# A change to a kernel

A Trainium2 kernel in raw Bass. Each change is traced through the code before it is run; then its result is given, and at the end why.

## The inputs

From the reference program:

~~~python
kernel_name = 'mk_decoder_preln_d2_seqx_r8_962f89'
~~~

The reference program's inputs, by name, type and shape:

~~~text
x: float32 [16, 64, 128]
ctx_1024: float32 [16, 64, 128]
mask_Bx1x1xS2_fk0: float32 [16, 1, 1, 64]
L0_attn_Wq: float32 [128, 128]
L0_attn_Wk: float32 [32, 128]
L0_attn_Wv: float32 [32, 128]
L0_attn_Wp: float32 [128, 128]
L0_attn_q_gain: float32 [16]
L0_xattn_Wq: float32 [128, 128]
L0_xattn_bq: float32 [128]
L0_xattn_Wk: float32 [128, 128]
L0_xattn_bk: float32 [128]
L0_xattn_Wv: float32 [128, 128]
L0_xattn_bv: float32 [128]
L0_xattn_Wo: float32 [128, 128]
L0_xattn_bo: float32 [128]
L0_ffn_gate_w: float32 [128, 8]
L0_ffn_w1: float32 [8, 128, 512]
L0_ffn_w2: float32 [8, 512, 128]
L0_ffn_w3: float32 [8, 128, 512]
L1_attn_Wqk_w: float32 [256, 128]
L1_attn_Wqk_b: float32 [256]
L1_attn_Wv_w: float32 [128, 128]
L1_attn_Wv_b: float32 [128]
L1_attn_Wn_w: float32 [16, 128]
L1_attn_Wn_b: float32 [16]
L1_attn_Wo_w: float32 [128, 128]
L1_attn_Wo_b: float32 [128]
L1_ffn_w1: float32 [128, 512]
L1_ffn_b1: float32 [512]
L1_ffn_w2: float32 [512, 128]
L1_ffn_b2: float32 [128]
~~~

## The kernel

This version passes the check below. Parts that the changes do not touch are left out, as marked.

~~~python
from contextlib import ExitStack
import numpy as np
import concourse.bass as bass
from concourse import mybir
F32 = mybir.dt.float32
BF16 = mybir.dt.bfloat16
I32 = mybir.dt.int32
ALU = mybir.AluOpType
ACT = mybir.ActivationFunctionType
X = mybir.AxisListType.X
P = 128
D = 128
BATCH, SEQ = 16, 64
NT = BATCH * SEQ // P
NQ = NT // 2
H, HD, NG, NR = 16, 8, 4, 4
E, F, FC = 8, 512, 4
# ... lines 18 to 23 stand in the diff
OW = H * AUG
FIX = 256.0
# ... lines 26 to 28 left out
SIZE = (4, 4)
# ... lines 30 to 40 left out
JOBS = [(j[0], int(j[1])) for j in (
    "A0 A1 A3 A2 A4 B0 B1 B3 B2 A7 A6 A5 B4 B7 B5 B6 D0 D2 D1 D3 D4 D5 D7 D6").split()]
# ... lines 43 to 49 stand in the diff
    'rotB': -30, 'route': -300, 'rstd': -100, 'scat': -30, 'scores': 30, 'shift': -10, 'sim': 300, 'stats': -30,
    'take': -100, 'text': 30, 'textin': 30, 'tk': 30, 'tkin': -300, 'tn': -30, 'tnT': -300, 'tnin': -30,
# ... lines 52 to 62 stand in the diff
    def add(name, i, engine, cost, after, bank=None, emptied_by=()):
        st[name, i] = (engine, cost, [a for a in after if a and a[1] >= 0], bank, emptied_by)
    where = {j: n for n, j in enumerate(JOBS)}
    a_jobs, d_jobs = ([n for n, (L, _) in enumerate(JOBS) if L == k] for k in "AD")
    for n, (L, t) in enumerate(JOBS):
        def before(name, n=n):
            return name, n - DEEP
        A, masked = L == "A", L != "D"
# ... lines 71 to 75 left out
        add("front", n, "vector", 1.68 if A else 0.38, [("rstd", n), before("xT"), k >= 4 and ("rotB", a_jobs[k - 4])])
        add("xT", n, "tensor", 0.1, [("front", n), before("proj"), before("projv")], "Mp", [("xTin", n)])
# ... lines 78 to 88 stand in the diff
            add("proj", n, "tensor", 0.45 if L == "B" else 0.9, [("xTin", n), filled], "Qp", [("take", n)])
        if L == "D":
# ... lines 91 to 103 left out
        add("values", n, "tensor", 1.92, [("exps" if masked else "shift", n), L == "D" and ("add", n), A and ("qkvout", n),
                                          L == "B" and ("tvin", t // 2), before("yT")], "Op", [("norm", n)])
# ... lines 106 to 113 left out
    for i in range(4):
        add("tk", i, "tensor", 1.6, [("textin", i // 2 * 2), ("textin", i // 2 * 2 + 1), ("params", 0)], f"FU{i % 2}", [("tkin", i)])
# ... lines 116 to 122 stand in the diff
        add("text", i, "tensor", 0.25, [], "Mp", [("textin", i)])
        add("textin", i, "scalar", 0.42, [("text", i)])
# ... lines 125 to 127 left out
    for q in range(NQ):
# ... lines 129 to 133 left out
        add("logits", q, "tensor", 0.4, [("pTin", q)], "Mp", [("lgcopy", q)])
        add("lgcopy", q, "vector", 0.2, [("logits", q), ("mults", GROUP[2 * q] - 1)])
# ... lines 136 to 145 stand in the diff
        add("gath", i, "pool", 1.0, [("Y", u) for u in range(UNITS) if UNIT[u][0] == GROUP[i // 2]])
    for t in range(NT):
# ... lines 148 to 157 left out
        add("gu", u, "tensor", 0.88, [("xgTin", u // 2), ("W", u // 2)], f"FU{u % 2}", [("gate", u)])
# ... lines 159 to 163 left out
    for p in range(NQ):
# ... lines 165 to 173 left out
        add("got", p, "tensor", 0.45, [("pickin", p)], "Op", [("gadd", p)])
# ... lines 175 to 177 left out
        add("zT", p, "tensor", 0.22, [("znorm", p)], "Qp", [("zTin", p)])
        add("zTin", p, "scalar", 0.42, [("zT", p), ("sim", p)])
# ... lines 180 to 191 stand in the diff
            turn_of[name, i] = name, last[name]
        last[name] = i
# ... lines 194 to 196 left out
def plan():
    st, turn_of = stages()
    followers, path = {}, {}
    for s, (_, _, after, _, _) in st.items():
# ... lines 201 to 213 left out
    order = {e: [] for e in engines}
    ready = {e: [] for e in engines}
    missing = {s: len(st[s][2]) for s in st}
# ... lines 217 to 224 stand in the diff
            empties.setdefault(r, []).append(s)
    def banks(s):
        return ("FU0", "FU1") if st[s][3] == "FU" else (st[s][3],)
    events = [(t, 1, ()) for t in free_at.values()]
    while events:
        now = min(e[0] for e in events)
        for event in sorted(e for e in events if e[0] == now):
            events.remove(event)
            s = event[2]
            if not s:
                continue
# ... lines 236 to 241 stand in the diff
                    ready[st[f][0]].append(f)
# ... lines 243 to 253 stand in the diff
                order[e].append(s)
                waiting.discard(s)
# ... lines 256 to 262 left out
def build(nc, d, out):
    ctx = ExitStack()
    with ctx:
        def sb(name, shape, dt=F32):
            return ctx.enter_context(nc.sbuf_tensor(name, shape, dt))
        def sem(name):
            return ctx.enter_context(nc.semaphore(name))
# ... lines 270 to 278 left out
        text = sb("text", [P, NT, D])
# ... lines 280 to 283 left out
        ident, emask = const(P), const(4)
        causalT, causal_add, causalT_add = const(64), const(64), const(64)
        rope_c, rope_s = const(20, HD), const(20, HD)
        iota8, iota64 = const(E), const(64)
        before_tok, ebase, ltri = const(P), const(E), const(E, E)
        params_a = sb("params_a", [P, d["params_a"].shape[1]])
        param = carve(params_a)
        w_qkv, w_p, gain = param(192), param(D), param(20)
        params = sb("params", [P, d["params"].shape[1]])
# ... lines 293 to 299 left out
        f_w1, f_b1, f_w2, f_b2 = param(F), param(FC), param(FC, D), param(D)
        wbuf = sb("wbuf", [P, WB, WROW])
        identb = sb("identb", [P, P], BF16)
        causal_b, causalT_b = sb("causal_b", [P, 64], BF16), sb("causalT_b", [P, 64], BF16)
# ... lines 304 to 306 left out
        before_b = sb("before_b", [P, P], BF16)
        tern = sb("tern", [P, 320], BF16)
        tq = sb("tq", [P, 320])
        wabs = sb("wabs", [P, 4])
        alphas = sb("alphas", [P, 4])
        inv_alphas = sb("inv_alphas", [P, 4])
        alpha20 = sb("alpha20", [P, 20])
        cgain, sgain = sb("cgain", [P, 20, HD]), sb("sgain", [P, 20, HD])
        e20, ginv = sb("e20", [P, 20]), sb("ginv", [P, 4, 1])
        mask_row = sb("mask_row", [1, NT * P + P])
        shared = sb("keyT", [P, 8 * NT * P])
# ... lines 318 to 322 left out
        rstd = sb("rstd", [P, NT])
        norms, xnorm = sb("norms", [P, NT]), sb("xnorm", [P, NT])
        text_sum = sb("text_sum", [P, NT])
# ... lines 326 to 336 left out
        rms = sb("rms", [P, 2, 2, 20])
# ... lines 338 to 377 left out
        base, hot, kept, zz, chosen = (by_group(n, lambda n, _: [P, 2, n, E]) for n in ("base", "hot", "kept", "zz", "chosen"))
        thr, zsum, slot_f = (by_group(n, lambda n, _: [P, 2, n]) for n in ("thr", "zsum", "slot_f"))
        mult = by_group("mult", lambda n, _: [P, 2, n], shared=False)
        slot, home = (by_group(n, lambda n, _: [P, 2, n], I32, shared=False) for n in ("slot", "home"))
        tied, absl, place = (by_group(n, lambda n, _: [P, n, E]) for n in ("tied", "absl", "place"))
# ... lines 383 to 390 left out
        xzT = sb("xzT", [P, 2, P])
        sim, sim2 = sb("sim", [P, 2, 64]), sb("sim2", [P, 2, 64])
# ... lines 393 to 399 stand in the diff
        quarter = sb("quarter", [P, 1])
        Sp = ctx.enter_context(nc.psum_tensor("Sp", [P, 1024], F32))
        FU = ctx.enter_context(nc.psum_tensor("FU", [P, 2, 512], F32))
        Qp = ctx.enter_context(nc.psum_tensor("Qp", [P, 512], F32))
        Op = ctx.enter_context(nc.psum_tensor("Op", [P, 512], F32))
        Mp = ctx.enter_context(nc.psum_tensor("Mp", [P, 512], F32))
        AC = ctx.enter_context(nc.psum_tensor("AC", [P, 512], F32))
        dma_x, dma_text, dma_const, dma_param_a, dma_param = (sem(n) for n in (
            "x_loaded", "text_loaded", "consts_loaded", "params_a_loaded", "params_loaded"))
        w_loaded, xg_loaded, y_stored = ([sem(f"{n}{i}") for i in range(WB)] for n in ("w_loaded", "xg_loaded", "y_stored"))
# ... lines 410 to 417 stand in the diff
        text_mm, text_in, tn_mm, tn_in = sem("text_mm"), sem("text_in"), sem("tn_mm"), sem("tn_in")
        S = {n: sem("S_" + n) for n in (
            "var_ready rstd_ready xn_ready xT_mm xT_in proj_mm projv_mm turn_mm took scores_mm shifted maxT_mm q_shifted again_mm "
            "exps_ready pv_mm normed quantised yT_mm yT_in out_mm x_updated biased qkv_in rms_ready rms_in rotated added n_in").split()}
# ... lines 422 to 428 stand in the diff
        def nth(n, kinds):
            return sum(k in kinds for k in kind[:n])
# ... lines 431 to 435 left out
        def _(sp):
            sp.dma_start(params_a[:, :], d["params_a"]).then_inc(dma_param_a, 16)
            sp.dma_start(text[:, :, :], d["ctx"].rearrange("(t p) n -> p t n", p=P)).then_inc(dma_text, 16)
# ... lines 439 to 444 stand in the diff
            def weights_in(u):
                g, j = UNIT[u]
                sp.wait_ge(C["tab_ready"], g + 1)
                if u >= WB:
                    sp.wait_ge(C["down_mm"], u - WB + 1)
                row = sp.value_load(tab[g][0:1, 0, j:j + 1], min_val=0, max_val=(E - 1) * P)
                sp.dma_start(wbuf[:, u % WB, :], d["w"][bass.ds(row, P), :]).then_inc(w_loaded[u % WB], 16)
            def rows_in(u):
                g, j = UNIT[u]
                sp.wait_ge(C["tab_ready"], g + 1)
                sp.wait_ge(scattered[g], 16 * 2 * SIZE[g])
                if u >= WB:
                    sp.wait_ge(C["xgT_mm"], u - WB + 1)
                row = sp.value_load(tab[g][0:1, 1, j:j + 1], min_val=0, max_val=E * REGION - P)
                sp.dma_start(xg[:, u % WB, :], d["xg"][g][bass.ds(row, P), :]).then_inc(xg_loaded[u % WB], 16)
# ... lines 460 to 463 left out
            pieces = dict(W=weights_in, X=rows_in, Y=rows_out)
# ... lines 465 to 472 left out
        def _(pool):
# ... lines 474 to 485 left out
            def unit_h(u):
# ... lines 487 to 490 left out
            def rstd_one(n):
# ... lines 492 to 494 left out
            def add_out_bias(n):
                t = tile[n]
                pool.wait_ge(dma_param, 16)
                pool.wait_ge(S["xn_ready"], n + 1)
                nc.gpsimd.tensor_tensor(x[:, t, :], x[:, t, :], b_out[kind[n]], ALU.add).then_inc(S["biased"], 1)
            def scatter(i):
# ... lines 501 to 503 left out
                pool.wait_ge(C["xn_ready"], t // 2 + 1)
                pool.wait_ge(cleared, 16 * NGRP)
                nc.gpsimd.indirect_dma_start(d["xg"][g], bass.IndirectOffsetOnAxis(slot[g][:, k, t - FIRST[g]:t - FIRST[g] + 1], 0),
                                             xall[:, t, :], None).then_inc(scattered[g], 16)
            def gather(i):
# ... lines 509 to 511 left out
                for b in range(WB):
                    pool.wait_ge(y_stored[b], 16 * len(range(b, UNITS_END[g], WB)))
# ... lines 514 to 528 stand in the diff
                power(rms[:, i % 2, 1, :], rms[:, i % 2, 0, :], minus_half).then_inc(S["rms_in"], 1)
            def text_norms(_):
                pool.wait_ge(tsum_ready, 1)
                power(norms[:, :], text_sum[:, :], half_).then_inc(tnorm_ready, 1)
            def rstd_experts(q):
                tt = slice(2 * q, 2 * q + 2)
                pool.wait_ge(C["var_ready"], q + 1)
                power(rstd[:, tt], powed[:, 0, tt], minus_half).then_inc(C["rstd_ready"], 1)
            def powers_match(p):
                tt = slice(2 * p, 2 * p + 2)
                pool.wait_ge(G["var_ready"], p + 1)
                power(rstd[:, tt], powed[:, 0, tt], minus_half)
                power(xnorm[:, tt], powed[:, 1, tt], half_).then_inc(G["powers_ready"], 1)
            def rstd_last(p):
# ... lines 543 to 549 stand in the diff
        @block.tensor
        def _(pe):
            mm, tr = nc.tensor.matmul, nc.tensor.transpose
            reader = {}
            def fill(bank, *readers):
# ... lines 555 to 566 stand in the diff
                    pe.wait_ge(w_loaded[u % WB], 16 * (u // WB + 1))
# ... lines 568 to 583 left out
            def turn_rows(u):
                pe.wait_ge(xg_loaded[u % WB], 16 * (u // WB + 1))
                fill("Mp", (C["xgT_in"], u + 1))
                tr(Mp[:, 0:P], xg[:, u % WB, :], ident).then_inc(C["xgT_mm"], 1)
# ... lines 588 to 594 stand in the diff
                    mm(Mp[:, s_ * E:n], ones_b[:, :], hot_b[g][:, 0:n - s_ * E], start=False, stop=s_ == SIZE[g] - 1,
# ... lines 596 to 600 left out
            def turn_x(n):
                fill("Mp", (S["xT_in"], n + 1))
                pe.wait_ge(S["xn_ready"], n + 1)
# ... lines 604 to 607 left out
                ins.then_inc(S["xT_mm"], 1)
            def project(n):
                L, b = kind[n], n % DEEP
# ... lines 611 to 617 stand in the diff
                fill("Qp", (S["took"], n + 1))
# ... lines 619 to 626 left out
            def project_values(n):
                fill("Mp", (S["added"], nth(n, "D") + 1))
                pe.wait_ge(S["xT_in"], n + 1)
                mm(Mp[:, 0:D + H], xnT[:, n % DEEP, :], w_v["D"], start=True, stop=True).then_inc(S["projv_mm"], 1)
# ... lines 631 to 647 left out
            def turn(n):
# ... lines 649 to 685 left out
            def scores(n):
                L = kind[n]
# ... lines 688 to 793 left out
            def turn_last(p):
                pe.wait_ge(Z["xn_ready"], p + 1)
                turn_two(Qp, "Qp", xz, Z["xT_mm"], (Z["xT_in"], p + 1))
            def hidden(k):
                def piece(p):
                    bank, name = ((Qp, "Qp"), (Mp, "Mp"))[k]
                    fill(name, (Z["h_in"], 2 * p + k + 1))
                    pe.wait_ge(Z["xT_in"], p + 1)
                    for i in range(2):
                        c = 2 * k + i
                        ins = mm(bank[:, 256 * i:256 * i + 256], f_w1[:, c * P:c * P + P],
                                 xzT[:, :, :].rearrange("p t n -> p (t n)"), start=True, stop=True)
                    ins.then_inc(Z["h_mm"], 1)
# ... lines 807 to 823 stand in the diff
                          gu=gate_up, down=down, gT=turn_match, sim=similarity, pickT=turn_pick,
                          got=get_rows, zT=turn_last, zh0=hidden(0), zh1=hidden(1), zout=last_out)
# ... lines 826 to 828 left out
        def _(act):
# ... lines 830 to 851 left out
            def qkv_out(n):
# ... lines 853 to 860 left out
                nc.scalar.activation(vtok[:, i % 4, :, 0:HD], Mp[:, 160:192].rearrange("p (g c) -> p g c", c=HD), ACT.Copy,
                                     scale=gav[:, i % 4, :]).then_inc(S["qkv_in"], 1)
# ... lines 863 to 939 left out
            def match_turned(p):
                act.wait_ge(G["xT_mm"], p + 1)
                if p:
                    act.wait_ge(Z["h_mm"], 2 * p)
                copy_two(xzT[:, :, :], Qp).then_inc(G["xT_in"], 1)
            def pick_turned(p):
# ... lines 946 to 948 left out
                copy_two(pickT[:, :, :], Qp).then_inc(G["pickT_in"], 1)
            def last_turned(p):
                act.wait_ge(Z["xT_mm"], p + 1)
                act.wait_ge(G["sim_mm"], p + 1)
                copy_two(xzT[:, :, :], Qp).then_inc(Z["xT_in"], 1)
            def hidden_out(k):
                def piece(p):
                    act.wait_ge(Z["h_mm"], 2 * p + k + 1)
# ... lines 957 to 981 stand in the diff
        def _(dve):
            v = nc.vector
            count = [0]
            def link(ins):
                count[0] += 1
                ins.then_inc(step, 1)
                dve.wait_ge(step, count[0])
# ... lines 989 to 1005 left out
            parts = ((0, 128), (128, 160), (160, 192))
# ... lines 1007 to 1009 left out
            v.tensor_reduce(wabs[:, 3:4], w_p, X, ALU.add, apply_absolute_value=True).then_inc(wabs_ready, 1)
            def job_stats(n):
# ... lines 1012 to 1016 left out
                moments([t]).then_inc(S["var_ready"], 1)
# ... lines 1018 to 1053 stand in the diff
                if n >= DEEP:
                    dve.wait_ge(S["xT_mm"], n - DEEP + 1)
                if L == "A":
# ... lines 1057 to 1061 left out
                    ins.then_inc(S["xn_ready"], 1)
                else:
                    normalise(xn[:, b, :], t).then_inc(S["xn_ready"], 1)
# ... lines 1065 to 1099 left out
                v.tensor_tensor(vn[:, n % DEEP, :], Mp[:, 0:D + H], b_v["D"], ALU.add).then_inc(S["added"], 1)
# ... lines 1101 to 1160 left out
                    v.tensor_tensor(x[:, t, :], x[:, t, :], (AC if OUT_BANK[L] == "AC" else Op)[:, 0:D], ALU.add)\
                        .then_inc(S["x_updated"], 1)
            def two(t0):
                return x[:, t0:t0 + 2, :].rearrange("p t n -> p (t n)")
            def both(g, a):
                return a.unsqueeze(1).to_broadcast([P, 2, SIZE[g], E])
# ... lines 1167 to 1175 left out
            def route(g):
# ... lines 1177 to 1179 left out
                lg = base[g][:, 0, :, :]
# ... lines 1181 to 1185 left out
            def slots(g):
# ... lines 1187 to 1194 left out
            def table(g):
# ... lines 1196 to 1206 left out
                link(v.tensor_tensor(nth_of[g][:, :], steps, nth_of[g][:, :], ALU.subtract))
                v.tensor_copy(tab[g][:, 0, :], expert[g][:, :])
# ... lines 1209 to 1215 stand in the diff
                link(v.tensor_tensor(place[g][:, :, :], place[g][:, :, :], shift_of[:, :].unsqueeze(1).to_broadcast([P, SIZE[g], E]), ALU.add))
# ... lines 1217 to 1232 stand in the diff
                link(v.tensor_reduce(zsum[g][:, :, :], zz[g][:, :, :, :], X, ALU.add))
                link(v.reciprocal(zsum[g][:, :, :], zsum[g][:, :, :]))
                v.tensor_scalar(mult[g][:, :, :], zsum[g][:, :, :], 0.5, None, ALU.mult).then_inc(C["mult_ready"], 1)
            def combine(t):
# ... lines 1237 to 1243 left out
            def gate(u):
# ... lines 1245 to 1263 left out
                ins.then_inc(G["pick_ready"], 1)
            def nodes(p, k):
# ... lines 1266 to 1309 stand in the diff
                for j in range(2):
                    ins = v.tensor_scalar(xz[:, j, :], text[:, 2 * i + j, :], norms[:, 2 * i + j:2 * i + j + 1], None, ALU.mult)
                ins.then_inc(tn_ready, 1)
            def experts_stats(q):
                dve.wait_ge(S["x_updated"], max(job("B", 2 * q), job("B", 2 * q + 1)) + 1)
                moments([2 * q, 2 * q + 1]).then_inc(C["var_ready"], 1)
            def experts_norm(q):
                dve.wait_ge(C["rstd_ready"], q + 1)
                for t in (2 * q, 2 * q + 1):
                    ins = normalise(xall[:, t, :], t)
                ins.then_inc(C["xn_ready"], 1)
# ... lines 1321 to 1325 left out
            def match_stats(p):
# ... lines 1327 to 1330 left out
            def match_norm(p):
# ... lines 1332 to 1343 left out
                ins.then_inc(G["xn_ready"], 1)
            def add_rows(p):
                dve.wait_ge(G["got_mm"], p + 1)
                v.tensor_tensor(two(2 * p), two(2 * p), Op[:, 0:256], ALU.add).then_inc(G["x_updated"], 1)
                dve.wait_ge(G["x_updated"], p + 1)
                moments([2 * p, 2 * p + 1]).then_inc(Z["var_ready"], 1)
            def last_norm(p):
                dve.wait_ge(Z["rstd_ready"], p + 1)
                dve.wait_ge(G["xT_mm"], p + 1)
                for i in range(2):
                    ins = normalise(xz[:, i, :], 2 * p + i)
                ins.then_inc(Z["xn_ready"], 1)
            pieces = dict(stats=job_stats, front=front, rotA=rotate_a, rotB=rotate_b, add=add_bias, shift=shift, qadd=shift_queries,
# ... lines 1357 to 1363 stand in the diff
            for stage, i in order["vector"]:
                pieces[stage](i)
def layout(a):
    f = np.float32
    order = np.array([4 * (h % 4) + h // 4 for h in range(H)])
    place = np.array([8 * r + 4 * c + e for c in range(2) for r in range(2) for e in range(4)])
    def heads(m, axis, order=order):
        shape = m.shape[:axis] + (H, HD) + m.shape[axis + 1:]
        return np.take(m.reshape(shape), order, axis).reshape(m.shape)
    def slots(m, fill=0.0):
# ... lines 1374 to 1381 left out
    keep = np.arange(64)[None, :] <= at[:, None]
# ... lines 1383 to 1386 left out
    rope_c = np.broadcast_to(np.concatenate([c, c], 1)[:, None], (P, 20, HD))
    rope_s = np.broadcast_to(np.concatenate([s, -s], 1)[:, None], (P, 20, HD))
# ... lines 1389 to 1393 left out
    w_qkv = np.concatenate([heads(a["L0_attn_Wq"].T, 1, order[place]), a["L0_attn_Wk"].T, a["L0_attn_Wv"].T], 1)
    gain = np.concatenate([a["L0_attn_q_gain"][order[place]], np.ones(4, f)])
# ... lines 1396 to 1402 left out
    def split(c):
        return np.stack([np.where(emask[:, e:e + 1] > 0, c, f(0)) for e in range(4)], 2)
    params = [slots(a[n + "Wq"]), slots(a[n + "Wk"]), a[n + "Wv"], a[n + "Wo"]]
# ... lines 1406 to 1437 left out
~~~

## The check

Each version is built for the chip and then run in the instruction-level simulator with its race detector on. The run must end, and the outputs must be finite and agree with the reference within bounds. A version can fail by a data race, a semaphore race, a deadlock, NaN or inf, wrong values, a read of memory that it has not written, or a refusal by the build. The simulator fills memory that was never written with NaN and refuses most reads of bytes that still belong to an earlier tile. The race detector takes semaphore waits and drains, with what follows from them, as order. Queue order serves between TensorE's matmuls and transposes, except in the row-tile case below; on another engine it does not order a compute instruction's write after an earlier compute instruction's read, whatever the distance. It also counts as data races, when nothing orders them, two engines on one PSUM bank and 32-partition quadrant, reads included; two matmuls from different row tiles of one tiling mode into one bank and quadrant; and two Pool instructions in which different Q7 cores both read or both write the same 16 partitions, the cores being counted from each operand's start partition. A wait on an engine's compute instruction covers its earlier compute instructions. Most reads of SBUF or PSUM bytes last written under another tensor's name are refused, padding included.

## Change 1, to the kernel above

~~~diff
--- before.py
+++ after.py
@@ -18,6 +18,8 @@
 SCALE = float(1.0 / np.sqrt(np.float32(HD)))
 MASKED = -1.0e30
 MAGIC = 1.5 * 2.0 ** 23
+GRID256 = 1.5 * 2.0 ** 15
+GRID64 = 1.5 * 2.0 ** 17
 LN_EPS = 1e-5
 RMS_EPS = float(np.finfo(np.float32).eps)
 AUG = HD + 1
@@ -43,7 +45,7 @@
 URGENCY = {
     'W': 10, 'X': -100, 'Y': -100, 'add': 10, 'best': -100, 'bias': 30, 'blend0': -10, 'comb': -30,
     'down': -300, 'exps': 10, 'finish': 300, 'front': -10, 'gT': -100, 'gTin': -100, 'gadd': -300, 'gate': 100,
-    'gath': 100, 'gelu': -300, 'gnorm': 300, 'got': 100, 'gpow': 30, 'gstats': -30, 'gu': -30, 'h': 300,
+    'gath': 100, 'gelu0': -300, 'gelu1': -300, 'gnorm': 300, 'got': 100, 'gpow': 30, 'gstats': -30, 'gu': -30, 'h': 300,
     'ha0': 100, 'ha1': 10, 'lgcopy': -30, 'logits': 300, 'maxT': 300, 'mix': -100, 'mults': -300, 'nexp': -10,
     'norm': 300, 'out': 10, 'pT': 30, 'pTin': -10, 'pad': 100, 'params': -30, 'pickT': 30, 'pickin': 30,
     'proj': 10, 'projv': 300, 'prstd': -100, 'pstats': -300, 'qadd': 30, 'qkvout': 100, 'rank': 30, 'rotA': 10,
@@ -52,11 +54,14 @@
     'tnorm2': 30, 'tp0': 30, 'tp1': 10, 'tpin0': -10, 'tpin1': 10, 'tv': 10, 'tvin': 10, 'update': 300,
     'values': -300, 'xT': 30, 'xTin': -30, 'xgT': 10, 'xgTin': -300, 'yT': 100, 'yTin': -30, 'yq': -300,
     'ysave': -300, 'zT': -30, 'zTin': -30, 'zh0': -100, 'zh1': 10, 'znorm': 30, 'zout': -30, 'zpow': -30,}
-LANDING = {'scat': 2.5, 'gath': 2.6, 'W': 4.6, 'X': 2.0, 'Y': 2.8}
+LANDING = {'scat': 3.0, 'gath': 2.8, 'W': 5.0, 'X': 2.6, 'Y': 4.2}
 AHEAD = 3
 LATENCY = {"tensor": 0.26, "scalar": 0.12, "vector": 0.08, "pool": 0.06, "sp": 0.05}
-WARM = 0.23
+WARM = 0.18
+PACE = 0.42
+REST = 1.5
 SPARE = ("FU0", "FU1", "AC", "Qp", "Mp", "Op", "Sp")
+START = {"vector": 10.3, "scalar": 6.0, "tensor": 9.3, "pool": 8.0, "sp": 14.0}
 OUT_BANK = {"A": "AC", "B": "AC", "D": "Op"}
 def stages():
     st = {}
@@ -78,11 +83,11 @@
         add("xTin", n, "scalar", 0.32, [("xT", n), before("proj"), before("projv")])
         filled = n > 0 and ("turn" if JOBS[n - 1][0] == "A" else "proj", n - 1)
         if A:
-            add("proj", n, "tensor", 0.1, [("xTin", n), k >= 4 and ("values", a_jobs[k - 4])], "Mp", [("qkvout", n)])
+            add("proj", n, "tensor", 0.1, [("xTin", n), ("tern", 0), k >= 4 and ("values", a_jobs[k - 4])], "Mp", [("qkvout", n)])
             add("qkvout", n, "scalar", 0.72, [("proj", n), k >= 2 and ("rotB", a_jobs[k - 2])])
             add("rotA", n, "vector", 0.57, [("qkvout", n)])
             add("rms", n, "pool", 3.58, [("rotA", n)])
-            add("rotB", n, "vector", 1.43, [("rms", n), k >= 2 and ("turn", a_jobs[k - 2])])
+            add("rotB", n, "vector", 1.43, [("rms", n), ("gains", 0), k >= 2 and ("turn", a_jobs[k - 2])])
             add("turn", n, "tensor", 0.35, [("rotB", n), filled], "Qp", [("take", n)])
         else:
             add("bias", n, "pool", 0.45, [("front", n), ("params", 0)])
@@ -116,7 +121,10 @@
         add("tkin", i, "scalar", 2.84, [("tk", i)])
         add("tv", i, "tensor", 0.45, [("textin", i), ("params", 0)], "Mp", [("tvin", i)])
         add("tvin", i, "vector", 0.45, [("tv", i)])
-    add("params", 0, "vector", 0.2, [("front", where["A", 1])])
+    add("tern", 0, "vector", 1.6, [])
+    add("gains", 0, "vector", 0.75, [])
+    add("params", 0, "vector", 0.2, [("front", a_jobs[2])])
+    add("tsum", 0, "vector", 2.55, [])
     add("tnorm", 0, "pool", 1.75, [("tsum", 0)])
     add("tnorm2", 0, "vector", 0.45, [("tnorm", 0)])
     for i in range(NQ):
@@ -136,10 +144,12 @@
     for g in range(NGRP):
         add("route", g, "vector", 2.7, [("lgcopy", (FIRST[g] + SIZE[g]) // 2 - 1), ("rank", g - 1)])
         add("rank", g, "tensor", 0.3, [("route", g)], "Mp", [("slots", g)])
-        add("slots", g, "vector", 1.6, [("rank", g)])
-        add("table", g, "vector", 2.3, [("slots", g)])
-        add("spread", g, "vector", 3.6, [("table", g)])
-        add("zexp", g, "scalar", 0.3, [("spread", g)])
+        add("slots", g, "vector", 1.1, [("rank", g)])
+        add("table", g, "vector", 2.9, [("slots", g)])
+        add("home", g, "vector", 1.7, [("table", g)])
+        add("near", g, "vector", 1.2, [("home", g)])
+        add("kept", g, "vector", 1.6, [("near", g)])
+        add("zexp", g, "scalar", 0.3, [("kept", g)])
         add("mults", g, "vector", 0.95, [("zexp", g)])
     for i in range(2 * NT):
         add("scat", i, "pool", 1.0, [("slots", GROUP[i // 2]), ("pnorm", i // 4)])
@@ -180,12 +190,11 @@
         for k in range(2):
             add(f"zh{k}", p, "tensor", 0.8, [("zTin", p), k == 1 and ("zh0", p)], ("Qp", "Mp")[k], [(f"ha{k}", p)])
             add(f"ha{k}", p, "scalar", 0.88, [(f"zh{k}", p), (f"nodes{k}", p - 1), *((("again", n) for n in range(len(JOBS))) if p == 0 else ()), k == 1 and ("ha0", p)])
-            add(f"nodes{k}", p, "vector", 2.1, [(f"ha{k}", p), (f"blend{k}", p - 1), k == 1 and ("nodes0", p)])
-            add(f"blend{k}", p, "vector", (0.92, 3.1)[k], [(("mix", "gelu")[k], p), ("zout", p - 1)])
-        add("mix", p, "pool", 4.1, [("gelu", p)])
-        add("gelu", p, "scalar", 3.3, [("nodes0", p), ("nodes1", p), ("blend1", p - 1), ("blend0", p - 1)])
+            add(f"nodes{k}", p, "vector", 1.6, [(f"ha{k}", p), (f"blend{k}", p - 1), ("nodes0", p) if k else ("nodes1", p - 1)])
+            add(f"blend{k}", p, "vector", 2.5, [(f"gelu{k}", p), ("zout", p - 1)])
+            add(f"gelu{k}", p, "scalar", (1.9, 1.25)[k], [(f"nodes{k}", p), (f"blend{k}", p - 1), ("gelu0", p) if k else ("gelu1", p - 1)])
         add("zout", p, "tensor", 1.85, [("blend0", p), ("blend1", p)], "Mp", [("finish", p)])
-        add("finish", p, "vector", 1.57, [("zout", p)])
+        add("finish", p, "vector", 1.2, [("zout", p)])
     last, turn_of = {}, {}
     for name, i in sorted(st):
         if name in last:
@@ -217,8 +226,8 @@
     for s in st:
         if not missing[s]:
             ready[st[s][0]].append(s)
-    free_at = {"vector": 12.0, "scalar": 6.0, "tensor": 13.0, "pool": 9.0, "sp": 9.0}
-    full, empties = {}, {}
+    free_at = dict(START)
+    full, freed, empties, fill_at = {}, {}, {}, 0.0
     waiting = set(turn_of.values()) | set(turn_of)
     for s, (_, _, _, bank, emptied_by) in st.items():
         for r in emptied_by:
@@ -236,6 +245,7 @@
             for filler in empties.get(s, ()):
                 for bank in banks(filler):
                     full[bank] -= 1
+                    freed[bank] = now
             for f in followers.get(s, ()):
                 missing[f] -= 1
                 if not missing[f]:
@@ -243,11 +253,17 @@
         for e in engines:
             can = [s for s in ready[e] if not any(full.get(k) for k in banks(s)) and turn_of.get(s) not in waiting] if free_at[e] <= now else []
             if e == "tensor" and not can and free_at[e] <= now and any(ev[2] for ev in events):
-                spare = [k for k, name in enumerate(SPARE) if not full.get(name)]
-                if spare:
-                    order[e].append(("keep_warm", spare[0]))
-                    free_at[e] = now + WARM
-                    events.append((free_at[e], 1, ()))
+                if now < fill_at:
+                    if (fill_at, 1, ()) not in events:
+                        events.append((fill_at, 1, ()))
+                    continue
+                rested = [(freed.get(name, 0.0), k) for k, name in enumerate(SPARE) if not full.get(name)]
+                if not rested or min(rested)[0] > now - REST:
+                    continue
+                order[e].append(("keep_warm", min(rested)[1]))
+                free_at[e] = now + WARM
+                fill_at = now + PACE
+                events.append((free_at[e], 1, ()))
             if can:
                 s = max(can, key=lambda c: (urgency[c], c))
                 ready[e].remove(s)
@@ -393,7 +409,7 @@
         best = [sb(f"best{i}", [P, 2]) for i in range(2)]
         pick = sb("pick", [P, 2, P])
         pickT = sb("pickT", [P, 2, P])
-        ha, hi_, hn, g0, g1, hd = (shared[:, 1024 * i:1024 * i + 1024].rearrange("p (k n) -> p k n", k=2) for i in range(6))
+        ha, hi_, hn, g0, g1 = (shared[:, 1024 * i:1024 * i + 1024].rearrange("p (k n) -> p k n", k=2) for i in range(5))
         fo = sb("fo", [P, 2 * D])
         hq = sb("hq", [P, FC, 256])
         b1x = sb("b1x", [P, FC])
@@ -410,8 +426,8 @@
         scattered = [sem(f"scattered{g}") for g in range(NGRP)]
         gathered = [sem(f"gathered{t}") for t in range(NT)]
         stored = sem("stored")
-        before_ready, cleared = sem("before_ready"), sem("cleared")
-        presets, step, pool_step = sem("presets_done"), sem("dve_step"), sem("pool_step")
+        tables_ready, alphas_ready, cleared = sem("tables_ready"), sem("alphas_ready"), sem("cleared")
+        presets, step = sem("presets_done"), sem("dve_step")
         wabs_ready, alpha_mm, tern_ready = sem("wabs_ready"), sem("alpha_mm"), sem("tern_ready")
         tsum_ready, tnorm_ready, tn_ready = sem("tsum_ready"), sem("tnorm_ready"), sem("tn_ready")
         mask_loaded, tk_mm, tk_in, tv_mm, tv_in = (sem(n) for n in ("mask_loaded", "tk_mm", "tk_in", "tv_mm", "tv_in"))
@@ -422,7 +438,8 @@
         C = {n: sem("C_" + n) for n in "var_ready rstd_ready xn_ready xT_mm xT_in logits_mm lg_in hot_ready rank_mm rank_took slot_ready "
              "tab_ready home_ready z_ready zexp_ready mult_ready xgT_mm xgT_in gu_mm u_in gated h_ready down_mm y_saved x_updated".split()}
         G = {n: sem("G_" + n) for n in "var_ready powers_ready xn_ready xT_mm xT_in sim_mm pick_ready pickT_mm pickT_in got_mm x_updated".split()}
-        Z = {n: sem("Z_" + n) for n in "b1_ready var_ready rstd_ready xn_ready xT_mm xT_in h_mm h_in node_ready f_ready gelu_ready mixed hq_ready out_mm fin".split()}
+        Z = {n: sem("Z_" + n) for n in "b1_ready var_ready rstd_ready xn_ready xT_mm xT_in h_mm h_in node_ready f_ready gelu_ready out_mm fin".split()}
+        Z["hq_ready"] = [sem(f"Z_hq_ready{k}") for k in range(2)]
         kind = [L for L, _ in JOBS]
         tile = [t for _, t in JOBS]
         order = plan()
@@ -439,6 +456,7 @@
             sp.dma_start(params[:, :], d["params"]).then_inc(dma_param, 16)
             sp.dma_start(mask_row[:, :], d["mask"]).then_inc(mask_loaded, 16)
             sp.wait_ge(presets, PRESETS)
+            sp.wait_ge(dma_param, 16)
             for g in range(NGRP):
                 sp.dma_start(d["xg"][g].rearrange("(p c r) n -> p c (r n)", p=P, c=2 * max(SIZE)),
                              zeros[:, :].unsqueeze(1).to_broadcast([P, 2 * max(SIZE), 512])).then_inc(cleared, 16)
@@ -514,15 +532,6 @@
                 nc.gpsimd.indirect_dma_start(yr[:, t, k, :], None, d["yg"][g],
                                              bass.IndirectOffsetOnAxis(home[g][:, k, t - FIRST[g]:t - FIRST[g] + 1], 0))\
                     .then_inc(gathered[t], 16)
-            def mix(p):
-                a, b = g0[:, 0, :], g1[:, 0, :]
-                pool.wait_ge(Z["gelu_ready"], 2 * p + 1)
-                pool.wait_ge(Z["f_ready"], 2 * p + 1)
-                nc.gpsimd.tensor_tensor(b, b, a, ALU.subtract).then_inc(pool_step, 1)
-                pool.wait_ge(pool_step, 2 * p + 1)
-                nc.gpsimd.tensor_tensor(b, b, hi_[:, 0, :], ALU.mult).then_inc(pool_step, 1)
-                pool.wait_ge(pool_step, 2 * p + 2)
-                nc.gpsimd.tensor_tensor(b, b, a, ALU.add).then_inc(Z["mixed"], 1)
             def rms_power(n):
                 i = nth(n, "A")
                 pool.wait_ge(S["rms_ready"], i + 1)
@@ -543,7 +552,7 @@
                 tt = slice(2 * p, 2 * p + 2)
                 pool.wait_ge(Z["var_ready"], p + 1)
                 power(rstd[:, tt], powed[:, 0, tt], minus_half).then_inc(Z["rstd_ready"], 1)
-            pieces = dict(h=unit_h, bias=add_out_bias, scat=scatter, gath=gather, mix=mix, rstd=rstd_one, rms=rms_power, tnorm=text_norms, prstd=rstd_experts, gpow=powers_match,
+            pieces = dict(h=unit_h, bias=add_out_bias, scat=scatter, gath=gather, rstd=rstd_one, rms=rms_power, tnorm=text_norms, prstd=rstd_experts, gpow=powers_match,
                           zpow=rstd_last)
             for stage, i in order["pool"]:
                 pieces[stage](i)
@@ -555,12 +564,12 @@
                 for r in reader.get(bank, ()):
                     pe.wait_ge(*r)
                 reader[bank] = readers
-            pe.wait_ge(dma_const, 16)
             pe.wait_ge(presets, PRESETS)
             pe.wait_ge(wabs_ready, 4)
-            fill("Mp", (tern_ready, 2))
+            fill("Mp", (alphas_ready, 1))
             mm(Mp[:, 0:4], ones[:, :], wabs[:, :], start=True, stop=True).then_inc(alpha_mm, 1)
-            pe.wait_ge(tern_ready, 2)
+            pe.wait_ge(dma_const, 16)
+            pe.wait_ge(tables_ready, 1)
             def gate_up(v):
                 u, half = divmod(v, 2)
                 if half == 0:
@@ -588,7 +597,6 @@
             def rank(g):
                 fill("Mp", (C["rank_took"], g + 1))
                 pe.wait_ge(C["hot_ready"], g + 1)
-                pe.wait_ge(before_ready, 1)
                 n = SIZE[g] * E
                 mm(Mp[:, 0:n], before_b[:, :], hot_b[g][:, :], start=True, stop=False, skip_group_check=True)
                 for s_ in range(1, SIZE[g]):
@@ -611,7 +619,7 @@
                 pe.wait_ge(S["xT_in"], n + 1)
                 if L == "A":
                     if n == 0:
-                        pe.wait_ge(tern_ready, 3)
+                        pe.wait_ge(tern_ready, 1)
                     fill("Mp", (S["qkv_in"], nth(n, "A") + 1))
                     mm(Mp[:, 0:192], xintT[:, b, :], tern[:, 0:192], start=True, stop=True).then_inc(S["proj_mm"], 1)
                     return
@@ -807,17 +815,18 @@
                 return piece
             def last_out(p):
                 fill("Mp", (Z["fin"], p + 1))
-                pe.wait_ge(Z["hq_ready"], 2 * p + 2)
+                for k in range(2):
+                    pe.wait_ge(Z["hq_ready"][k], p + 1)
                 for i in range(2):
                     for c in range(FC):
                         ins = mm(Mp[:, P * i:P * i + P], hq[:, c, P * i:P * i + P], f_w2[:, c, :],
                                  start=(c == 0), stop=(c == FC - 1))
                 ins.then_inc(Z["out_mm"], 1)
             def keep_warm(k):
-                bank = {"FU0": FU[:, 0, :], "FU1": FU[:, 1, :], "AC": AC[:, :], "Qp": Qp[:, :], "Mp": Mp[:, :], "Op": Op[:, :],
-                        "Sp": Sp[:, 0:512]}[SPARE[k]]
+                bank = {"FU0": FU[:, 0, 0:384], "FU1": FU[:, 1, 0:384], "AC": AC[:, 0:384], "Qp": Qp[:, 0:384], "Mp": Mp[:, 0:384],
+                        "Op": Op[:, 0:384], "Sp": Sp[:, 0:384]}[SPARE[k]]
                 fill(SPARE[k])
-                mm(bank, identb[:, :], causal_b[:, :].unsqueeze(1).to_broadcast([P, 8, 64]), start=True, stop=True)
+                mm(bank, identb[:, :], causal_b[:, :].unsqueeze(1).to_broadcast([P, 6, 64]), start=True, stop=True)
             pieces = dict(keep_warm=keep_warm, xT=turn_x, proj=project, turn=turn, scores=scores, maxT=turn_max,
                           again=scores_again, projv=project_values, tk=text_keys, tv=text_values, values=values, yT=turn_y, out=project_out,
                           text=turn_text, tnT=turn_tnorm, pT=turn_quarter, logits=logits, xgT=turn_rows, rank=rank,
@@ -957,25 +966,26 @@
                     act.wait_ge(Z["b1_ready"], 1)
                     act.wait_ge(S["again_mm"], 2 * NT)
                     if p:
-                        act.wait_ge(Z["node_ready"], 2 * p + k - 1)
+                        act.wait_ge(Z["f_ready"], 2 * p + k - 1)
                     for i in range(2):
                         ins = nc.scalar.activation(ha[:, k, 256 * i:256 * i + 256], (Qp, Mp)[k][:, 256 * i:256 * i + 256],
-                                                   ACT.Identity, bias=b1x[:, 2 * k + i:2 * k + i + 1], scale=FIX)
+                                                   ACT.Identity, bias=b1x[:, 2 * k + i:2 * k + i + 1], scale=FIX / 64)
                     ins.then_inc(Z["h_in"], 1)
                 return piece
-            def gelus(p):
-                for k in range(2):
+            def gelus(k):
+                def piece(p):
                     act.wait_ge(Z["node_ready"], 2 * p + k + 1)
                     if p:
-                        act.wait_ge(Z["hq_ready"], 2 * p)
+                        act.wait_ge(Z["hq_ready"][k], p)
                     nc.scalar.activation(g0[:, k, :], hn[:, k, :], ACT.Gelu, scale=0.25)
                     nc.scalar.activation(g1[:, k, :], hn[:, k, :], ACT.Gelu, bias=quarter[:, :], scale=0.25)\
                         .then_inc(Z["gelu_ready"], 1)
+                return piece
             pieces = dict(xTin=x_turned, qkvout=qkv_out, take=take, exps=exps, nexp=decay, tkin=text_keys_in,
                           yTin=y_turned,
                           textin=text_turned, tnin=tnorm_turned, pTin=quarter_turned, zexp=route_exps,
                           xgTin=rows_turned, uo=unit_out, ysave=save_rows, gTin=match_turned, pickin=pick_turned,
-                          zTin=last_turned, ha0=hidden_out(0), ha1=hidden_out(1), gelu=gelus)
+                          zTin=last_turned, ha0=hidden_out(0), ha1=hidden_out(1), gelu0=gelus(0), gelu1=gelus(1))
             for stage, i in order["scalar"]:
                 pieces[stage](i)
         @block.vector
@@ -1018,36 +1028,40 @@
             dve.wait_ge(dma_x, 16)
             for n in range(AHEAD):
                 job_stats(n)
-            dve.wait_ge(dma_text, 16)
-            link(v.tensor_tensor(hq[:, :, :].rearrange("p c n -> p (c n)"), text[:, :, :].rearrange("p t n -> p (t n)"),
-                                 text[:, :, :].rearrange("p t n -> p (t n)"), ALU.mult))
-            v.tensor_reduce(text_sum[:, :], hq[:, :, :].rearrange("p c (a n) -> p (c a) n", n=D), X, ALU.add)\
-                .then_inc(tsum_ready, 1)
-            dve.wait_ge(dma_const, 16)
-            v.tensor_copy(identb[:, :], ident).then_inc(tern_ready, 1)
-            v.tensor_copy(before_b[:, :], before_tok).then_inc(before_ready, 1)
-            v.tensor_copy(causalT_b[:, :], causalT_add)
-            link(v.tensor_copy(causal_b[:, :], causal_add))
-            link(v.tensor_tensor(cgain[:, :, :], rope_c, gain.unsqueeze(2).to_broadcast([P, 20, HD]), ALU.mult))
-            link(v.tensor_tensor(sgain[:, :, :], rope_s, gain.unsqueeze(2).to_broadcast([P, 20, HD]), ALU.mult))
             dve.wait_ge(alpha_mm, 1)
             for i, n in enumerate((128, 32, 32, 128)):
                 ins = v.tensor_scalar(alphas[:, i:i + 1], Mp[:, i:i + 1], 1.0 / (n * D), 1e-8, ALU.mult, ALU.max)
-            ins.then_inc(tern_ready, 1)
+            ins.then_inc(alphas_ready, 1)
+            dve.wait_ge(alphas_ready, 1)
             link(v.memset(alpha20[:, :], 1.0))
             link(v.tensor_scalar(alpha20[:, 0:16], alpha20[:, 0:16], alphas[:, 0:1], None, ALU.mult))
             link(v.tensor_scalar(alpha20[:, 16:20], alpha20[:, 16:20], alphas[:, 1:2], None, ALU.mult))
-            link(v.reciprocal(inv_alphas[:, :], alphas[:, :]))
+            v.reciprocal(inv_alphas[:, :], alphas[:, :])
             link(v.reciprocal(e20[:, :], alpha20[:, :]))
             link(v.tensor_tensor(e20[:, :], e20[:, :], e20[:, :], ALU.mult))
             link(v.tensor_scalar(e20[:, :], e20[:, :], RMS_EPS, None, ALU.mult))
-            for i, (a, b) in enumerate(parts + ((192, 320),)):
-                src = w_qkv[:, a:b] if i < 3 else w_p
-                ins = v.tensor_scalar(tq[:, a:b], src, inv_alphas[:, i:i + 1], 1.0, ALU.mult, ALU.min)
-            link(ins)
-            link(v.tensor_scalar(tq[:, :], tq[:, :], -1.0, MAGIC, ALU.max, ALU.add))
-            v.tensor_scalar(tern[:, :], tq[:, :], MAGIC, None, ALU.subtract).then_inc(tern_ready, 1)
+            dve.wait_ge(dma_const, 16)
+            v.tensor_copy(identb[:, :], ident)
+            v.tensor_copy(before_b[:, :], before_tok)
+            v.tensor_copy(causalT_b[:, :], causalT_add)
+            v.tensor_copy(causal_b[:, :], causal_add).then_inc(tables_ready, 1)
             dve.wait_ge(presets, PRESETS)
+            def ternary(_):
+                for i, (a, b) in enumerate(parts + ((192, 320),)):
+                    src = w_qkv[:, a:b] if i < 3 else w_p
+                    ins = v.tensor_scalar(tq[:, a:b], src, inv_alphas[:, i:i + 1], 1.0, ALU.mult, ALU.min)
+                link(ins)
+                link(v.tensor_scalar(tq[:, :], tq[:, :], -1.0, MAGIC, ALU.max, ALU.add))
+                v.tensor_scalar(tern[:, :], tq[:, :], MAGIC, None, ALU.subtract).then_inc(tern_ready, 1)
+            def gains(_):
+                v.tensor_tensor(cgain[:, :, :], rope_c, gain.unsqueeze(2).to_broadcast([P, 20, HD]), ALU.mult)
+                link(v.tensor_tensor(sgain[:, :, :], rope_s, gain.unsqueeze(2).to_broadcast([P, 20, HD]), ALU.mult))
+            def text_sums(_):
+                dve.wait_ge(dma_text, 16)
+                link(v.tensor_tensor(hq[:, :, :].rearrange("p c n -> p (c n)"), text[:, :, :].rearrange("p t n -> p (t n)"),
+                                     text[:, :, :].rearrange("p t n -> p (t n)"), ALU.mult))
+                v.tensor_reduce(text_sum[:, :], hq[:, :, :].rearrange("p c (a n) -> p (c a) n", n=D), X, ALU.add)\
+                    .then_inc(tsum_ready, 1)
             def front(n):
                 L, t, b = kind[n], tile[n], n % DEEP
                 dve.wait_ge(S["rstd_ready"], n + 1)
@@ -1209,7 +1223,7 @@
                 link(v.scalar_tensor_tensor(nth_of[g][:, :], nth_of[g][:, :], 1.0 / max(SIZE) * P, expert[g][:, :], ALU.mult, ALU.add))
                 v.tensor_scalar(tab[g][:, 1, :], nth_of[g][:, :], float(max(SIZE)), float(E * REGION - P), ALU.mult, ALU.min)\
                     .then_inc(C["tab_ready"], 1)
-            def spread(g):
+            def home_slots(g):
                 dve.wait_ge(C["tab_ready"], g + 1)
                 link(v.tensor_tensor(shift_of[:, :], upto[:, :], tiles_of[:, :], ALU.subtract))
                 link(v.scalar_tensor_tensor(shift_of[:, :], shift_of[:, :], float(P), ebase, ALU.mult, ALU.subtract))
@@ -1217,16 +1231,19 @@
                 link(v.tensor_tensor(chosen[g][:, :, :, :], hot[g][:, :, :, :], both(g, place[g][:, :, :]), ALU.mult))
                 link(v.tensor_reduce(slot_f[g][:, :, :], chosen[g][:, :, :, :], X, ALU.add))
                 v.tensor_copy(home[g][:, :, :], slot_f[g][:, :, :]).then_inc(C["home_ready"], 1)
+            def threshold(g):
+                return thr[g][:, :, :].unsqueeze(3).to_broadcast([P, 2, SIZE[g], E])
+            def near(g):
                 lg = base[g][:, 0, :, :]
                 link(v.scalar_tensor_tensor(absl[g][:, :, :], lg, -1.0, lg, ALU.mult, ALU.max))
-                threshold = thr[g][:, :, :].unsqueeze(3).to_broadcast([P, 2, SIZE[g], E])
-                v.tensor_tensor(zz[g][:, :, :, :], both(g, lg), threshold, ALU.subtract)
-                link(v.tensor_tensor(kept[g][:, :, :, :], both(g, absl[g][:, :, :]), threshold, ALU.max))
+                v.tensor_tensor(zz[g][:, :, :, :], both(g, lg), threshold(g), ALU.subtract)
+                link(v.tensor_tensor(kept[g][:, :, :, :], both(g, absl[g][:, :, :]), threshold(g), ALU.max))
                 link(v.tensor_scalar(kept[g][:, :, :, :], kept[g][:, :, :, :], 1e-30, None, ALU.max))
+            def keep(g):
                 link(v.reciprocal(kept[g][:, :, :, :], kept[g][:, :, :, :]))
                 link(v.tensor_tensor(kept[g][:, :, :, :], kept[g][:, :, :, :], zz[g][:, :, :, :], ALU.mult))
                 link(v.tensor_scalar(kept[g][:, :, :, :], kept[g][:, :, :, :], -2.0 * JITTER, None, ALU.is_ge))
-                v.tensor_tensor(zz[g][:, :, :, :], base[g][:, :, :, :], threshold, ALU.subtract).then_inc(C["z_ready"], 1)
+                v.tensor_tensor(zz[g][:, :, :, :], base[g][:, :, :, :], threshold(g), ALU.subtract).then_inc(C["z_ready"], 1)
             def mults(g):
                 dve.wait_ge(C["zexp_ready"], g + 1)
                 link(v.tensor_tensor(zz[g][:, :, :, :], zz[g][:, :, :, :], kept[g][:, :, :, :], ALU.mult))
@@ -1266,44 +1283,37 @@
                 dve.wait_ge(Z["h_in"], 2 * p + k + 1)
                 if p:
                     dve.wait_ge(Z["gelu_ready"], 2 * p - 1 + k)
-                hi, n_ = hi_[:, k, :], hn[:, k, :]
-                link(v.tensor_scalar(hi, ha[:, k, :], MAGIC, MAGIC, ALU.add, ALU.subtract))
-                link(v.tensor_scalar(n_, hi, 1.0 / 64, -63.0 / 128, ALU.mult, ALU.add))
-                v.tensor_scalar(n_, n_, MAGIC, MAGIC, ALU.add, ALU.subtract).then_inc(Z["node_ready"], 1)
+                f, n_ = hi_[:, k, :], hn[:, k, :]
+                link(v.tensor_scalar(f, ha[:, k, :], GRID64, GRID64 + 0.5, ALU.add, ALU.subtract))
+                v.tensor_scalar(n_, f, MAGIC, MAGIC, ALU.add, ALU.subtract).then_inc(Z["node_ready"], 1)
                 dve.wait_ge(Z["node_ready"], 2 * p + k + 1)
-                v.scalar_tensor_tensor(hi, hi, 1.0 / 64, n_, ALU.mult, ALU.subtract).then_inc(Z["f_ready"], 1)
+                v.scalar_tensor_tensor(f, f, 0.5, n_, ALU.add, ALU.subtract).then_inc(Z["f_ready"], 1)
             def blend(p, k):
-                a, b, h = g0[:, k, :], g1[:, k, :], hd[:, k, :]
+                a, b = g0[:, k, :], g1[:, k, :]
                 if p:
                     dve.wait_ge(Z["out_mm"], p)
-                    dve.wait_ge(Z["hq_ready"], 2 * p)
-                if k == 0:
-                    dve.wait_ge(Z["mixed"], p + 1)
-                else:
-                    dve.wait_ge(Z["gelu_ready"], 2 * p + k + 1)
-                    dve.wait_ge(Z["f_ready"], 2 * p + k + 1)
-                    link(v.tensor_tensor(b, b, a, ALU.subtract))
-                    link(v.tensor_tensor(b, b, hi_[:, k, :], ALU.mult))
-                    link(v.tensor_tensor(b, b, a, ALU.add))
-                link(v.tensor_scalar(h, b, FIX, MAGIC, ALU.mult, ALU.add))
-                v.tensor_scalar(hq[:, 2 * k:2 * k + 2, :].rearrange("p c n -> p (c n)"), h, MAGIC, 1.0 / FIX,
-                                ALU.subtract, ALU.mult).then_inc(Z["hq_ready"], 1)
+                dve.wait_ge(Z["gelu_ready"], 2 * p + k + 1)
+                dve.wait_ge(Z["f_ready"], 2 * p + k + 1)
+                link(v.tensor_tensor(b, b, a, ALU.subtract))
+                link(v.tensor_tensor(b, b, hi_[:, k, :], ALU.mult))
+                link(v.tensor_tensor(b, b, a, ALU.add))
+                v.tensor_scalar(hq[:, 2 * k:2 * k + 2, :].rearrange("p c n -> p (c n)"), b, GRID256, GRID256,
+                                ALU.add, ALU.subtract).then_inc(Z["hq_ready"][k], 1)
             def finish(p):
                 dve.wait_ge(Z["out_mm"], p + 1)
                 if p:
                     dve.wait_ge(Z["fin"], p)
                 link(v.tensor_tensor(fo[:, :].rearrange("p (t n) -> p t n", t=2), Mp[:, 0:256].rearrange("p (t n) -> p t n", t=2),
                                      f_b2.unsqueeze(1).to_broadcast([P, 2, D]), ALU.add))
-                link(v.tensor_scalar(fo[:, :], fo[:, :], FIX, MAGIC, ALU.mult, ALU.add))
-                link(v.tensor_scalar(fo[:, :], fo[:, :], MAGIC, 1.0 / FIX, ALU.subtract, ALU.mult))
-                v.tensor_tensor(two(2 * p), two(2 * p), fo[:, :], ALU.add).then_inc(Z["fin"], 1)
+                link(v.tensor_scalar(fo[:, :], fo[:, :], GRID256, None, ALU.add))
+                v.scalar_tensor_tensor(two(2 * p), fo[:, :], GRID256, two(2 * p), ALU.subtract, ALU.add).then_inc(Z["fin"], 1)
             def text_inverse(_):
                 dve.wait_ge(tnorm_ready, 1)
                 link(v.tensor_scalar(norms[:, :], norms[:, :], 1e-12, None, ALU.max))
                 link(v.reciprocal(norms[:, :], norms[:, :]))
             def with_params(_):
                 dve.wait_ge(dma_param, 16)
-                v.tensor_scalar(b1x[:, :], f_b1, FIX, None, ALU.mult).then_inc(Z["b1_ready"], 1)
+                v.tensor_scalar(b1x[:, :], f_b1, FIX / 64, None, ALU.mult).then_inc(Z["b1_ready"], 1)
             def text_normalised(i):
                 if i:
                     dve.wait_ge(tn_mm, i)
@@ -1357,7 +1367,7 @@
                           tvin=text_values_in,
                           norm=norm, update=update, tnorm2=text_inverse, params=with_params,
                           tn=text_normalised, pstats=experts_stats, pnorm=experts_norm, lgcopy=logits_out, route=route, slots=slots, table=table, yq=quantise_y,
-                          spread=spread, mults=mults, gate=gate, comb=combine, gstats=match_stats, gnorm=match_norm,
+                          home=home_slots, near=near, kept=keep, tern=ternary, gains=gains, tsum=text_sums, mults=mults, gate=gate, comb=combine, gstats=match_stats, gnorm=match_norm,
                           best=best_row, gadd=add_rows, znorm=last_norm, nodes0=lambda p: nodes(p, 0),
                           nodes1=lambda p: nodes(p, 1), blend0=lambda p: blend(p, 0), blend1=lambda p: blend(p, 1),
                           finish=finish)
~~~

### Trace

**Step 1. The hunks in order.**
- Constants `GRID256`, `GRID64`. URGENCY: `gelu` becomes `gelu0`, `gelu1`.
- Planner numbers LANDING, WARM, PACE, REST, START.
- Stages: `proj` of A depends on `tern`, `rotB` on `gains`. New stages are `tern`, `gains`, `tsum`. `spread` splits into `home`, `near`, `kept`. `mix` goes, `gelu` splits, and the `nodes` and `blend` dependencies change.
- The `plan` loop paces `keep_warm` and records `freed`.
- Buffer `hd` goes. Semaphores `before_ready`, `pool_step`, `mixed` and single `hq_ready` go; `tables_ready`, `alphas_ready` and two `hq_ready` come.
- SP waits `dma_param` before clearing. Pool loses `mix`.
- PE preamble waits, `rank`, `project`, `last_out`, and `keep_warm` at 384 columns.
- ACT `hidden_out` and `gelus`. DVE preamble, routing pieces, `nodes`, `blend`, `finish`, `b1x`.

**Step 2. Does the planner still end and know every name?** `continue` runs only when `can` is empty, so no ready stage is skipped. An event at `fill_at` is added only when `now < fill_at`, so time advances. Warm matmuls need `any(ev[2] for ev in events)`, so they stop with the real work. START has the five engine names of LATENCY. The printed URGENCY has no `tnorm`, already a stage, so a missing key has a default; `tern`, `home` and `near` fit that. Before, `tnorm` named `("tsum", 0)` with no printed stage, so absent dependencies seem to be dropped; now it exists. The pieces dictionaries give `home`, `near`, `kept`, `tern`, `gains`, `tsum`, `gelu0` and `gelu1`.

**Step 3. Preamble handshake.** DVE increments `wabs_ready` to 4. PE waits presets and 4, runs the matmul into Mp, increments `alpha_mm`. DVE waits 1, reads Mp, the fourth read increments `alphas_ready`, and DVE waits on it before using `alphas`. `fill("Mp", (alphas_ready, 1))` records the reader, so the next Mp fill, a `keep_warm` included, waits for it. No cycle: DVE asks for nothing from PE except `alpha_mm`.
`v.reciprocal(inv_alphas...)` lost its link, but the next `link(v.reciprocal(e20...))` is waited on and a wait covers earlier DVE instructions. `ternary` reads it later.

**Step 4. Who writes identb, before_b, causal_b and causalT_b before PE reads them?** Four copies follow `dve.wait_ge(dma_const, 16)`, the last increments `tables_ready`, and PE waits 1 before any piece. The `before_ready` wait removed from `rank` is covered by that.

**Step 5. tern and gains.** `tern_ready` now reaches 1 and `project` for n == 0 waits 1; JOBS[0] is A0, so that is the first use in `project`. In `ternary`, four writes of tq are followed by `link(ins)`, then a linked step, then tern. In `gains`, the sgain link covers cgain, and `rotB` is planned after it. Whether `rotate_a` reads these tables is in left-out lines; only `rotB` received the dependency, fitting a `rotA` that prepares the sum for `rms`.

**Step 6. tsum.** It uses hq (4*256 = 1024) for text (8*128 = 1024). Blend later writes hq on the same queue, where order alone would not serve. Pool waits `tsum_ready`, raises `tnorm_ready`, and `text_inverse` waits for it; later links cover the reduce as well. The planned path tnorm, tnorm2, tn, sim, zTin puts blend after it. `text_normalised` reads text after that chain.
PE formerly inherited `dma_text` through `tern_ready`; whether `turn_text` waits for it itself is left out. That is a residual doubt.

**Step 7. keep_warm.** Output 384 equals 6*64, inside 512, one bank, start=True. It runs only in a bank that is not full, and `fill` carries the former reader's wait. The following writer is PE again, where queue order serves.

**Step 8. Routing split with shared buffers.** Could route(1) overwrite `base`, `kept` or `zz` while group 0 still needs them? `lgcopy` q=2 depends on `mults` of group 0, which follows zexp, kept, near, home. Route(1) needs lgcopy 3. Thus group 1 starts afterwards. Inside `near`, zz has no link of its own but the kept link behind it covers it; `keep` starts from linked data. `home_ready` and `z_ready` each still get one increment per group.

**Step 9. Final MLP counts.** `nodes0(p)` follows `nodes1(p-1)`, and `gelu0(p)` follows `gelu1(p-1)`, so the alternate counts hold.
- p=0: nodes0 waits h_in 1, node_ready becomes 1, f_ready 1. gelu0 waits node_ready 1 and raises gelu_ready to 1. blend0 waits 1 and 1, and raises hq_ready[0] to 1. k=1 uses 2. PE waits hq_ready 1 and 1.
- p=1: hidden_out waits f_ready 1 or 2, after nodes(0,k) read ha. nodes waits gelu_ready 1 or 2, the last read of hn. gelus waits hq_ready[k] 1, the last read of g0 and g1. blend waits out_mm 1, the last PE read of hq.
- p=3: f_ready 5 and 6, gelu_ready 5 and 6, hq_ready[k] 3, out_mm 3; PE then waits 4 and 4.
Plan edges exist for each wait. The write of hi_ in nodes(p,k) follows blend(p-1,k), whose product is linked. With `mix` gone, Pool holds no wait on these. ha0(p) after ha1(p-1) on ACT has no new edge; before zh0(p) lie zTin(p) and the xzT reuse wait `Z["h_mm"], 2 * p`, so ha1(p-1) is ready long earlier.

**Step 10. Arithmetic.** 1.5*2^15 has spacing 2^-8 and 1.5*2^17 has 2^-6, so the grids are 1/256 and 1/64. ha is now 4(h+b), since FIX/64 = 4, and b1x has the same factor. GRID64 + 0.5 is a multiple of 1/64, so the subtraction is exact and f = r - 0.5.
Is n still a floor? For r = 3 the tie 2.5 rounds to 2, where the old code gave 3. Then f + 0.5 - n = 1 and the blend returns g1(2) = gelu(0.75), equal to g0(3) up to rounding. For r = 3 + 1/64, n = 3 and the fraction is 1/64. The tie is harmless.
Blend rounds to 1/256 as before. `finish` stores fo + GRID256, already rounded, then subtracts it and adds x, exact as before; its write increments `fin`.

**Step 11. Remaining places.** Four semaphores go and four come. `hd` was a view, so space does not grow. SP's extra wait is on a DMA it issued earlier. `gath` has no plan edge to `home`, but Y comes long after the table, and `home` needs only DVE's own `tab_ready`. The new operands are SBUF fp32 on DVE.

**Step 12. Weighing.** No printed line gives a fault. The riskiest new access is the per-half reuse of g0 and g1 by ACT, closed by `act.wait_ge(Z["hq_ready"][k], p)`. What remains are left-out waits that earlier preamble order may have covered, and the reordered plan. The forecast is a pass.

Verdict before the run: it passes the check (chance of passing: 80 in 100).

### Result

The version passed the check.

## Why change 1 passed

A near version failed with a data race:

~~~text
PsumBankConflict: PSUM bank conflict (core 0): Activation READ(AC) and the earlier PE WRITE(AC) both use PSUM bank 7, partitions 0-31, and nothing orders them: the earlier instruction is PE instruction #309 and engine Activation is only synchronized with PE instructions through #304.
Prior Instruction I-2064 :  PE Matmult out=[dt.float32@AC_set+128:[[512, 128], [1, 384]]] in=[dt.bfloat16@causal_b_set:[[64, 128], [0, 6], [1, 64]], dt.bfloat16@identb_set:[[128, 128], [1, 128]]] start_tensor_calc=True stop_tensor_calc=True tile_size=(128, 128) tile_position=(0, 0) 
[cut]
~~~

From that version to this one:

~~~diff
--- before.py
+++ after.py
@@ -60,4 +60,6 @@
 WARM = 0.18
 PACE = 0.42
+REST = 1.5
+SPARE = ("FU0", "FU1", "AC", "Qp", "Mp", "Op", "Sp")
 START = {"vector": 10.3, "scalar": 6.0, "tensor": 9.3, "pool": 8.0, "sp": 14.0}
 OUT_BANK = {"A": "AC", "B": "AC", "D": "Op"}
@@ -226,5 +228,5 @@
             ready[st[s][0]].append(s)
     free_at = dict(START)
-    full, empties, fill_at = {}, {}, 0.0
+    full, freed, empties, fill_at = {}, {}, {}, 0.0
     waiting = set(turn_of.values()) | set(turn_of)
     for s, (_, _, _, bank, emptied_by) in st.items():
@@ -244,4 +246,5 @@
                 for bank in banks(filler):
                     full[bank] -= 1
+                    freed[bank] = now
             for f in followers.get(s, ()):
                 missing[f] -= 1
@@ -252,7 +255,11 @@
             if e == "tensor" and not can and free_at[e] <= now and any(ev[2] for ev in events):
                 if now < fill_at:
-                    events.append((fill_at, 1, ()))
+                    if (fill_at, 1, ()) not in events:
+                        events.append((fill_at, 1, ()))
                     continue
-                order[e].append(("keep_warm", 0))
+                rested = [(freed.get(name, 0.0), k) for k, name in enumerate(SPARE) if not full.get(name)]
+                if not rested or min(rested)[0] > now - REST:
+                    continue
+                order[e].append(("keep_warm", min(rested)[1]))
                 free_at[e] = now + WARM
                 fill_at = now + PACE
@@ -816,6 +823,9 @@
                                  start=(c == 0), stop=(c == FC - 1))
                 ins.then_inc(Z["out_mm"], 1)
-            def keep_warm(_):
-                mm(AC[:, 128:512], identb[:, :], causal_b[:, :].unsqueeze(1).to_broadcast([P, 6, 64]), start=True, stop=True)
+            def keep_warm(k):
+                bank = {"FU0": FU[:, 0, 0:384], "FU1": FU[:, 1, 0:384], "AC": AC[:, 0:384], "Qp": Qp[:, 0:384], "Mp": Mp[:, 0:384],
+                        "Op": Op[:, 0:384], "Sp": Sp[:, 0:384]}[SPARE[k]]
+                fill(SPARE[k])
+                mm(bank, identb[:, :], causal_b[:, :].unsqueeze(1).to_broadcast([P, 6, 64]), start=True, stop=True)
             pieces = dict(keep_warm=keep_warm, xT=turn_x, proj=project, turn=turn, scores=scores, maxT=turn_max,
                           again=scores_again, projv=project_values, tk=text_keys, tv=text_values, values=values, yT=turn_y, out=project_out,
~~~

The riskiest place is `keep_warm`, an extra TensorE write into PSUM banks that other engines read. The near version always wrote `AC[:, 128:512]`, with no wait and no check that the bank was free. Its message names that matmul, PE instruction #309, as the earlier write and an Activation read of AC as the later access. Activation was synchronised with PE only through #304. Likely the wait for the matmul that had filled AC gave that order, so #309, issued after it, was not covered.

This version closes both sides. The planner offers only banks passing `if not full.get(name)`, so none whose data the plan counts as still unread. `fill(SPARE[k])` runs `pe.wait_ge(*r)` for the recorded readers, so the last read ends before the warm matmul. A later reader waits for a later PE filler, and that wait covers the earlier warm matmul. `REST` and `freed` only choose a long-idle bank; the order comes from the `fill` wait and, for a later reader, from its wait for the later PE filler.

The deciding rule is that two engines may not touch one bank and 32-partition quadrant unordered, reads included. It stands in the message and in the PSUM skill page, which also says that disjoint columns do not help.

The trace in hindsight. The forecast was right. Step 7 decided it: it joined "a bank that is not full" with the `fill` wait and the PE successor. Step 12, however, ranked the g0/g1 reuse as riskiest, while the near run failed at `keep_warm`.

Step 9's "ready long earlier" is a guess about planned ACT order: readiness does not show that ha1(p-1) is issued before ha0(p). Step 11's "Y comes long after the table" is likewise a guess. Steps 5 and 6 left `rotate_a` and `turn_text` open because their lines are left out; the pass settles these for the simulator's check, not for the chip. The rechecked counts hold: 6*64 = 384, and at p=3 the waits are f_ready 5 and 6, hq_ready[k] 3, and PE 4.

To carry over. When filler matmuls are added to keep TensorE warm, check for each PSUM bank they write that its data has already been read and that a wait covers the last reader; columns disjoint from the live data give no protection.
